# A change to a kernel

A Trainium2 kernel in raw Bass. Each change is traced through the code before it is run; then its result is given, and at the end why.

## The inputs

The reference program's inputs, by name, type and shape:

~~~text
x: float32 [32, 64, 128]
ctx_1024: float32 [32, 64, 128]
fside_BxSx3_0: float32 [32, 64, 3]
L0_attn_gain: float32 []
L0_attn_w_q: float32 [128, 128]
L0_attn_w_k: float32 [128, 128]
L0_attn_w_v: float32 [128, 128]
L0_attn_w_o: float32 [128, 128]
L0_xattn_Wq: float32 [128, 128]
L0_xattn_bq: float32 [128]
L0_xattn_Wk: float32 [128, 128]
L0_xattn_bk: float32 [128]
L0_xattn_Wv: float32 [128, 128]
L0_xattn_bv: float32 [128]
L0_xattn_Wo: float32 [128, 128]
L0_xattn_bo: float32 [128]
L0_ffn_w_gate: int32 [384, 128]
L0_ffn_w_up: int32 [384, 128]
L0_ffn_w_down: int32 [128, 384]
L1_attn_w_q: float32 [128, 128]
L1_attn_s_q: float32 []
L1_attn_b_q: float32 [128]
L1_attn_w_k: float32 [128, 128]
L1_attn_s_k: float32 []
L1_attn_b_k: float32 [128]
L1_attn_w_v: float32 [128, 128]
L1_attn_s_v: float32 []
L1_attn_b_v: float32 [128]
L1_attn_w_o: float32 [128, 128]
L1_attn_s_o: float32 []
L1_attn_b_o: float32 [128]
L1_xattn_Wq: float32 [128, 128]
L1_xattn_bq: float32 [128]
L1_xattn_Wk: float32 [128, 128]
L1_xattn_bk: float32 [128]
L1_xattn_Wv: float32 [128, 128]
L1_xattn_bv: float32 [128]
L1_xattn_Wo: float32 [128, 128]
L1_xattn_bo: float32 [128]
L1_xattn_P: float32 [16, 16]
L1_ffn_w_gate: float32 [384, 128]
L1_ffn_w_up: float32 [384, 128]
L1_ffn_w_down: float32 [128, 384]
L2_attn_w_attn: float32 [128, 384]
L2_attn_w_proj: float32 [128, 128]
L2_xattn_ln_m_g: float32 [128]
L2_xattn_ln_m_b: float32 [128]
L2_xattn_ln_l_g: float32 [128]
L2_xattn_ln_l_b: float32 [128]
L2_xattn_Wq: float32 [128, 1024]
L2_xattn_Wkv: float32 [128, 2048]
L2_xattn_Wout: float32 [1024, 128]
L2_ffn_base_w: float32 [128, 128]
L2_ffn_base_b: float32 [128]
L2_ffn_lora_A: float32 [8, 128, 16]
L2_ffn_lora_B: float32 [8, 16, 128]
L2_ffn_router_w: float32 [8, 128]
L2_ffn_router_b: float32 [8]
L3_attn_Wq: float32 [128, 128]
L3_attn_Wk: float32 [128, 128]
L3_attn_Wv: float32 [128, 128]
L3_attn_conv_q: float32 [128, 4]
L3_attn_conv_k: float32 [128, 4]
L3_attn_conv_v: float32 [128, 4]
L3_attn_Wb: float32 [128, 4]
L3_attn_fir_s: float32 [128, 3]
L3_attn_fir_m: float32 [128, 15]
L3_attn_fir_l: float32 [128, 64]
L3_attn_gW1: float32 [2688, 256]
L3_attn_gb1: float32 [256]
L3_attn_gW2: float32 [256, 20]
L3_attn_gb2: float32 [20]
L3_attn_log_tau: float32 [4]
L3_attn_eps_logit: float32 [4, 5]
L3_attn_norm_w: float32 [32]
L3_attn_Wo: float32 [128, 128]
L3_xattn_Wq: float32 [128, 128]
L3_xattn_bq: float32 [128]
L3_xattn_Wk: float32 [128, 128]
L3_xattn_bk: float32 [128]
L3_xattn_Wv: float32 [128, 128]
L3_xattn_bv: float32 [128]
L3_xattn_Wo: float32 [128, 128]
L3_xattn_bo: float32 [128]
L3_ffn_router_w: float32 [128, 8]
L3_ffn_w1: float32 [8, 128, 128]
L3_ffn_w2: float32 [8, 128, 128]
L3_ffn_shared_gate_up: float32 [128, 256]
L3_ffn_shared_down: float32 [128, 128]
L3_ffn_shared_gate_w: float32 [128, 1]
~~~

## The kernel

This version passes the check below. Parts that the changes do not touch are left out, as marked.

~~~python
from contextlib import ExitStack
import numpy as np
import concourse.bass as bass
from concourse import mybir
ALU = mybir.AluOpType
ACT = mybir.ActivationFunctionType
AX = mybir.AxisListType.X
F32 = mybir.dt.float32
I32 = mybir.dt.int32
P = 128
SEQ = 64
B = 32
NTOK = B * SEQ
NT = NTOK // P
NS = 2
TS = 2
ST = TS * P
SQ = ST // SEQ
NITER = NT // (NS * TS)
H, HD = 16, 8
GR = 4
# ... lines 22 to 31 left out
def constants():
# ... lines 33 to 43 left out
    c["low1"] = (i32 == j32 + 1) & (i32 % 2 == 1)
    c["first_half"] = ((i // 32) % 2 == 0)
    c["ident32"] = (i % 32 == np.arange(32)[None, :])
# ... lines 47 to 52 stand in the diff
    c["sin_sel"] = np.pad(np.where(rows == d % 4, np.where(d < 4, -1.0, 1.0), 0.0), ((0, P - 8), (0, 0)))
    c["cos_sel"] = np.pad((rows - 4 == d % 4) * 1.0, ((0, P - 8), (0, 0)))
    k = np.arange(156)[None, :]
# ... lines 56 to 65 left out
    at, n = {}, 0
    for name, w in widths:
        at[name] = (n, w)
# ... lines 69 to 71 left out
A_W = [("L0a_gain", 1)] + [(f"L0x_{n}", w) for n, w in (("Wq", P), ("Wk", P), ("Wv", P), ("Wo", P), ("bq", 1),
# ... lines 73 to 75 left out
      [(f"L1x_{n}", w) for n, w in (("Wq", P), ("Wk", P), ("Wv", P), ("Wo", P), ("bq", 1), ("bk", 1), ("bv", 1),
       ("bo", P), ("P", H))]
RAW_W = [("L0a_w", 4 * P), ("L1f_w", 9 * P)]
# ... lines 79 to 90 stand in the diff
CW, NCW = offsets(C_W)
class Line:
    def __init__(self, sem, label, known):
        self.sem, self.label, self.known, self.made, self.n = sem, label, known, {}, 0
    def up(self, name=None):
        self.n += 1
        if name:
            assert name not in self.made, name
            self.made[name] = self.n
        return self.sem, 1
    def at(self, name):
        return self.sem, self.known.get((self.label, name), 1)
    def now(self):
        return self.sem, self.n
class Stream:
    def __init__(self, sems, label, known):
        self.pe, self.act, self.dve, self.pool = (Line(s, (label, n), known) for n, s in enumerate(sems))
# ... lines 108 to 110 left out
def bc(ap, axis, n):
    u = ap.unsqueeze(axis)
    shape = list(u.shape)
    shape[axis] = n
    return u.to_broadcast(shape)
def take_turns(programs):
    left = list(programs)
    steps = 0
    while left:
        for p in list(left):
            if next(p, "end") == "end":
# ... lines 122 to 128 stand in the diff
            return es.enter_context(nc.sbuf_tensor(name, shape, dt))
        def sem(name):
            return es.enter_context(nc.semaphore(name))
        X = sb("X", [P, NT, P])
        CT = sb("CT", [P, NTOK])
        CN = sb("CN", [P, NTOK])
# ... lines 135 to 144 stand in the diff
        MASKS = sb("MASKS", [P, 24])
        SM = sb("SM", [P, 64])
        PR5 = sb("PR5", [P, 44])
        PS = [es.enter_context(nc.psum_tensor(f"PS{s}", [P, 4, 512], F32)) for s in range(NS)]
        T, A, V, G, S = nc.tensor, nc.scalar, nc.vector, nc.gpsimd, nc.sync
        engine_names = ("pe", "act", "dve", "pool")
        main = Stream([sem(f"{e}_main") for e in engine_names], "main", known)
        streams = [Stream([sem(f"{e}_stream{s}") for e in engine_names], s, known)
                   for s in range(NS)]
        for s, st in enumerate(streams):
# ... lines 155 to 172 left out
        th = sb("th", [P, NT, 4])
# ... lines 174 to 178 left out
        def cc(name):
            o, w = CONST[name]
            return CC[:, o:o + w]
        def wa(name):
            o, w = AW[name]
            return WA[:, o:o + w]
        def wc(name):
            o, w = CW[name]
            return WC[:, o:o + w]
        ident = cc("ident")
        flat = AR[:, :, :].rearrange("p s n -> p (s n)")
        raw = flat[:, 0:NRAW]
        intw = flat[:, NRAW:NRAW + 9 * P].bitcast(I32)
        ctok = flat[:, 4096:4096 + NTOK].rearrange("p (t d) -> p t d", d=P)
        cnt = flat[:, 4096 + NTOK:4096 + 2 * NTOK].rearrange("p (t d) -> p t d", d=P)
        stat = flat[:, 8704:8704 + NSTAT]
        fs = flat[:, 14336:14336 + NT * 3].rearrange("p (t c) -> p t c", c=3)
        w4 = raw[:, 0:4 * P].rearrange("p (w d) -> p w d", d=P)
        sq4 = flat[:, 14464:14464 + 4 * P].rearrange("p (w d) -> p w d", d=P)
# ... lines 198 to 211 stand in the diff
        S.dma_start(WC[:, :], cw_d).then_inc(wc_there, 16)
        every = [main, *streams]
        names = {}
        def all_done():
            lines = [line for st in every for line in st.lines if line.n]
            for eng in (T, A, V, G, S):
                for line in lines:
                    eng.wait_ge(line.sem, line.n)
            sems = [line.sem.num for st in every for line in st.lines]
# ... lines 221 to 226 left out
        def vector_prologue():
            v, a, g = main.dve, main.act, main.pool
            V.wait_ge(ctx_there, 16)
# ... lines 230 to 232 left out
            for t in range(NT):
                V.bn_aggr(mv2[:, t, :], bn6[:, t, :]).then_inc(*v.up("ctx.var" if t == NT - 1 else None))
            V.memset(SM[:, :], 0.0).then_inc(*v.up())
            V.wait_ge(raw_there, 16)
            V.tensor_reduce(s9[:, :], w9, AX, ALU.max, apply_absolute_value=True).then_inc(*v.up())
# ... lines 238 to 402 left out
        def scalar_norm(st, k):
            yield
            A.wait_ge(*st.pe.at(f"{k}.xt"))
            A.copy(st.xt[:, :], st.ps[:, 0, 0:ST]).then_inc(*st.act.up(f"{k}.xt"))
            yield
# ... lines 408 to 414 left out
        def scalar_values(st, k, bank):
            A.wait_ge(*st.pe.at(f"{k}.values"))
            for g in range(2):
                rows = slice(64 * g, 64 * g + 64)
# ... lines 419 to 450 left out
        def tensor_weigh(st, k, AT, line, ready):
# ... lines 452 to 455 left out
            for r in range(GR):
                T.wait_ge(*line.at(f"{ready}{r}"))
                for h in range(2):
                    for q in range(SQ):
                        o = (r * SQ + q) * P + SEQ * h
                        rows = slice(64 * (q % 2), 64 * (q % 2) + 64)
# ... lines 462 to 490 left out
        def tensor_attention(st, k, w, src, mix=False, rope=False):
# ... lines 492 to 518 left out
            else:
# ... lines 520 to 523 left out
                for q in range(SQ):
                    for r in range(GR):
                        rows = slice(32 * r, 32 * r + 32)
# ... lines 527 to 540 left out
        def scalar_attention(st, k, w, masks=None, mix=None, rope=False, scale_v=1.0):
# ... lines 542 to 545 left out
            if mix is not None:
# ... lines 547 to 551 left out
                for g in range(H):
                    if g % 8 >= 5:
                        A.activation(qp[:, :, g, :], qf.rearrange("p (q t) -> p q t", q=SQ), ACT.Copy,
                                     scale=mix[:, g:g + 1]).then_inc(*a.up(f"{k}.qp{g}"))
            else:
                km = ar[:, 2 * ST:4 * ST].rearrange("p (q h t) -> p q h t", q=SQ, h=2)
                if rope:
# ... lines 559 to 562 left out
                    for n, (dst, mask) in enumerate(((qm, "parity"), (km, "pair"))):
                        A.activation(dst[:, :, 1, :], rq[:, 0, n, :].rearrange("p (q t) -> p q t", q=SQ), ACT.Copy,
                                     scale=cc(mask)[:, 1:2]).then_inc(*a.up(f"{k}.operands" if n else None))
                else:
                    for h in range(2):
                        o = masks + 4 + 2 * h
                        A.activation(km[:, :, h, :], ps[:, 2, 0:ST].rearrange("p (q t) -> p q t", q=SQ), ACT.Identity,
                                     scale=MASKS[:, o:o + 1], bias=MASKS[:, o + 1:o + 2]).then_inc(*a.up())
# ... lines 571 to 582 left out
        def vector_attention(st, k, w, masks=None, mix=None, rope=None, scale_o=1.0):
# ... lines 584 to 634 left out
        def tensor_l0_attention(st):
# ... lines 636 to 638 left out
            vt, mm = ar[:, 1024:1024 + ST], ar[:, 2048:2560]
# ... lines 640 to 649 left out
            for q in range(SQ):
                rows = slice(SEQ * (q % 2), SEQ * (q % 2) + SEQ)
# ... lines 652 to 662 left out
            for q in range(SQ):
                rows = slice(SEQ * (q % 2), SEQ * (q % 2) + SEQ)
# ... lines 665 to 813 left out
        def vector_part_a(st, i):
# ... lines 815 to 827 left out
            V.tensor_reduce(st.sc[:, 4:5], st.xt[:, :], AX, ALU.max, apply_absolute_value=True).then_inc(*v.up())
# ... lines 829 to 840 left out
        V.memset(SM[:, :], 0.0).then_inc(*main.dve.up())
        all_done()
        with nc.Fori(0, NITER) as i:
            steps = [take_turns([part(st, i) for st in streams])
# ... lines 845 to 850 stand in the diff
        TH = [flat[:, 13312 + 1536 * n:14848 + 1536 * n].rearrange("p (k n) -> p k n", k=3) for n in range(2)]
        NC = 4
        CH = NTOK // NC
        XY = mybir.AxisListType.XY
        bank = [PS[n // 4][:, n % 4, :] for n in range(8)]
        def chunk(t, c):
            return t[:, :, c * CH:(c + 1) * CH]
        def tensor_scale(name, col, after=None):
            p, v = main.pe, main.dve
            if after:
                T.wait_ge(*v.at(f"{after}.scale"))
            T.wait_ge(*v.at(f"{name}.most"))
            T.transpose(bank[7][0:1, 0:P], col, ident).then_inc(*p.up(f"{name}.row"))
            T.wait_ge(*v.at(f"{name}.top"))
            T.matmul(bank[7][:, P:P + 1], lhsT=cc("one_row")[0:1, :], rhs=top[:, :], start=True, stop=True).then_inc(
                *p.up(f"{name}.top"))
        def vector_scale(name, dst, factor=None):
            p, v = main.pe, main.dve
            V.wait_ge(*p.at(f"{name}.row"))
            V.tensor_reduce(top[:, :], bank[7][0:1, 0:P], AX, ALU.max).then_inc(*v.up(f"{name}.top"))
# ... lines 871 to 893 left out
            tensor_scale("up", AM[:, 9:10])
# ... lines 895 to 951 left out
        def vector_l1_ffn():
# ... lines 953 to 1008 left out
            V.tensor_scalar(CN[:, :], CN[:, :], wc("L2x_mg"), wc("L2x_mb"), ALU.mult, ALU.add).then_inc(*v.up())
# ... lines 1010 to 1018 left out
        def scalar_prepare_c():
            a = main.act
            A.wait_ge(wc_there, 16)
            A.activation(PR5[:, 4:24], wc("L3a_eps"), ACT.Tanh, scale=0.5).then_inc(*a.up("paths.tanh"))
            A.activation(SM[:, 0:4], wc("L3a_tau"), ACT.Abs).then_inc(*a.up())
            A.wait_ge(*a.now())
            A.activation(SM[:, 0:4], SM[:, 0:4], ACT.Exp, scale=-1.0).then_inc(*a.up())
            A.wait_ge(*a.now())
            A.activation(SM[:, 0:4], SM[:, 0:4], ACT.Ln, bias=1.0).then_inc(*a.up("paths.log"))
        def vector_prepare_c():
            a, v, ta = main.act, main.dve, SM[:, 0:4]
            V.wait_ge(*a.at("paths.log"))
            V.scalar_tensor_tensor(ta, wc("L3a_tau"), 0.0, ta, ALU.max, ALU.add).then_inc(*v.up())
            V.tensor_scalar(PR5[:, 4:24], PR5[:, 4:24], 0.1, 0.1, ALU.mult, ALU.add).then_inc(*v.up())
            V.wait_ge(*v.now())
            V.tensor_scalar(ta, ta, 0.5, None, ALU.add).then_inc(*v.up())
            V.tensor_reduce(PR5[:, 28:32], PR5[:, 4:24].rearrange("p (h c) -> p h c", c=5), AX, ALU.add).then_inc(*v.up())
# ... lines 1036 to 1044 stand in the diff
        def tensor_l2_attention(st):
            k, ps, ar = "L2a", st.ps, st.ar
            w = wc("L2a_w")
            dst = ar[:, 1024:2048].rearrange("p (k q h t) -> p k q h t", k=2, q=SQ, h=2)
            yield from tensor_norm(st, k)
            T.wait_ge(*st.act.at(f"{k}.xt"))
# ... lines 1051 to 1058 left out
            for q in range(SQ):
                for r in range(GR):
                    rows = slice(32 * r, 32 * r + 32)
# ... lines 1062 to 1073 left out
        def scalar_l2_attention(st):
            k, ps, ar, a = "L2a", st.ps, st.ar, st.act
            lo, f = ar[:, 0:512], ar[:, 512:1024]
# ... lines 1077 to 1082 left out
            for h in range(2):
                A.activation(dst[:, 1, :, h, :], f[:, ST:2 * ST].rearrange("p (q t) -> p q t", q=SQ), ACT.Copy,
                             scale=cc("pair")[:, h:h + 1]).then_inc(*a.up(f"{k}.keys" if h else None))
# ... lines 1086 to 1091 left out
        def vector_l2_attention(st):
            k, ps, ar, v = "L2a", st.ps, st.ar, st.dve
            lo, f = ar[:, 0:512], ar[:, 512:1024]
# ... lines 1095 to 1127 left out
        def tensor_l2_cross(st):
# ... lines 1129 to 1139 left out
            for half in range(TS):
                k = f"L2x{half}"
                q0 = 2 * half
                kvt = st.kvt[:, q0:q0 + 2, :]
# ... lines 1144 to 1199 left out
        def scalar_l2_cross(st):
# ... lines 1201 to 1206 left out
            A.activation(st.kvt[:, :, SEQ:KV2], ps[:, 0, 0:ST].rearrange("p (q t) -> p q t", q=SQ), ACT.Identity,
                         scale=wc("L2x_lg"), bias=wc("L2x_lb")).then_inc(*a.up("L2x.latents"))
# ... lines 1209 to 1301 left out
                V.tensor_tensor(ties, ties, bc(cc("before").rearrange("p (e j) -> p e j", e=NE), 1, TS),
                                ALU.mult).then_inc(*v.up())
# ... lines 1304 to 1307 left out
        def tensor_l2_ffn(st):
            k, ps, ar = "L2f", st.ps, st.ar
            ws = ar[:, 0:ST].rearrange("p (j n) -> p j n", j=TS)
            wt = ar[:, ST:2 * ST]
# ... lines 1312 to 1342 left out
        def vector_l2_ffn(st):
# ... lines 1344 to 1363 left out
            V.tensor_reduce(mx, lg, AX, ALU.add).then_inc(*v.up())
# ... lines 1365 to 1369 left out
            V.tensor_tensor(lg, lg, bc(mx, 2, NE), ALU.mult).then_inc(*v.up())
# ... lines 1371 to 1381 left out
        def pool_l2_ffn(st):
            k = "L2f"
            yield from pool_norm(st, k)
            G.tensor_tensor(st.xb[:, :, :], st.x[:, :, :], bc(wc("L2f_bb"), 1, TS), ALU.add).then_inc(
# ... lines 1386 to 1403 stand in the diff
                    return ar[:, D0 + base + 256 * k:D0 + base + 256 * k + 256].rearrange("p (n k) -> p n k", k=32)
                self.gram, self.g32 = blocks(0, 1280), blocks(1, 1280)
# ... lines 1406 to 1414 left out
        def tensor_l3_attention(st):
            k, ps, sc, d = "L3a", st.ps, st.sc, Delta(st)
            p, a, v = st.pe, st.act, st.dve
            def products(name, bank, lhs, rhs, pair=0):
                for n in range(8):
                    for b, rows in enumerate(d.quarters):
                        src = d.quarters[b ^ pair]
                        m = T.matmul(ps[rows, bank, n * 32:(n + 1) * 32], lhsT=lhs[src, n, :], rhs=rhs(src, n),
                                     start=True, stop=True)
# ... lines 1424 to 1436 stand in the diff
                for j in range(TS):
                    m = T.matmul(ps[:, 2, 16 + (n * TS + j) * 4:16 + (n * TS + j) * 4 + 4],
# ... lines 1439 to 1450 stand in the diff
                        t0, t1 = j * P + 32 * b, j * P + 32 * (b ^ 1 if b % 2 == 0 else b)
                        for o, t in ((0, t0), (64, t1)):
                            T.matmul(ps[rows, h, o + j * 32:o + j * 32 + 32], lhsT=d.k_t[feats, t0:t0 + 32],
                                     rhs=d.k_t[feats, t:t + 32], start=True, stop=True)
# ... lines 1455 to 1463 left out
            T.wait_ge(*a.at(f"{k}.g32"))
            for n in range(1, 5):
# ... lines 1466 to 1471 stand in the diff
                else:
# ... lines 1473 to 1478 stand in the diff
            products(f"{k}.z", 1, d.g32, lambda src, n: d.yv[src, n, :], pair=1)
            yield
            T.wait_ge(*v.at(f"{k}.z"))
            products(f"{k}.w", 2, d.ttc, lambda src, n: d.zv[src, n, :])
            yield
            T.wait_ge(*v.at(f"{k}.w"))
            for n in range(8):
                for g in range(2):
                    rows = slice(64 * g, 64 * g + 64)
                    m = T.matmul(ps[rows, 0, n * 32:(n + 1) * 32], lhsT=d.lt[rows, n, :], rhs=d.wv[rows, n, :],
# ... lines 1489 to 1499 stand in the diff
                m = T.transpose(ps[0:80, 0, j * P:(j + 1) * P], sc[:, 320 + 80 * j:400 + 80 * j], ident)
            m.then_inc(*p.up(f"{k}.moments"))
            yield
            T.wait_ge(*a.at(f"{k}.moments"))
# ... lines 1504 to 1523 left out
            for j in range(TS):
                m = T.matmul(ps[:, 3, ST + j * P:ST + (j + 1) * P], lhsT=st.ot[:, j * P:(j + 1) * P], rhs=wc("L3a_Wo"),
                             start=True, stop=True)
            m.then_inc(*p.up(f"{k}.out"))
            yield
# ... lines 1529 to 1557 stand in the diff
                   ps[:, :, 0:64].rearrange("p h (j k) -> p h j k", j=TS)).then_inc(*a.up(f"{k}.gc"))
            A.activation(d.g32.rearrange("p (h j) k -> p h j k", h=4),
# ... lines 1560 to 1573 stand in the diff
            yield
            A.wait_ge(*p.at(f"{k}.hidden"))
            for c in range(2):
                A.activation(d.hg[:, c * ST:(c + 1) * ST], ps[:, 1, c * ST:(c + 1) * ST], ACT.Gelu,
                             bias=wc("L3a_gb1")[:, c:c + 1]).then_inc(*a.up(f"{k}.gelu" if c else None))
# ... lines 1579 to 1584 left out
            A.square(d.sq2, d.o).then_inc(*a.up(f"{k}.mixed_squares"))
            A.wait_ge(*p.at(f"{k}.mixture_t"))
            A.copy(st.ot[:, :], ps[:, 3, 0:ST]).then_inc(*a.up(f"{k}.mixture_t"))
            yield
            yield
# ... lines 1590 to 1641 stand in the diff
                            bc(bc(cc("within"), 1, TS), 1, 4), ALU.mult).then_inc(*v.up(f"{k}.local"))
            dd8 = bc(sc[:, 48:56], 2, 32)
            V.tensor_tensor(d.pc, d.gram, bc(cc("low1"), 1, 8), ALU.mult).then_inc(*v.up())
            V.wait_ge(*v.now())
            V.tensor_tensor(d.pc, d.pc, dd8, ALU.mult).then_inc(*v.up())
            V.wait_ge(*v.now())
            V.tensor_tensor(d.tc, bc(cc("ident32"), 1, 8), d.pc, ALU.subtract).then_inc(*v.up())
# ... lines 1649 to 1660 stand in the diff
                    V.wait_ge(*v.now())
                    V.transpose(d.ttc, d.tc).then_inc(*v.up(f"{k}.inverse{n}"))
# ... lines 1663 to 1695 stand in the diff
            vector_rsqrt(v, sc[:, 112:152], raw3[:, 1, :], sc[:, 152:192])
            V.wait_ge(*v.now())
            V.tensor_tensor(stt[:, :, 3], raw3[:, 1, :], sc[:, 112:152], ALU.mult).then_inc(*v.up(f"{k}.moments"))
# ... lines 1699 to 1710 left out
            V.tensor_tensor(lg4, lg4, bc(bc(PR5[:, 0:4], 2, 5), 1, TS), ALU.mult).then_inc(*v.up())
            V.wait_ge(*v.now())
            V.tensor_reduce(mx, lh, AX, ALU.max).then_inc(*v.up())
            V.wait_ge(*v.now())
            V.tensor_tensor(lh, lh, bc(mx, 2, 5), ALU.subtract).then_inc(*v.up(f"{k}.below"))
            yield
            V.wait_ge(*a.at(f"{k}.exps"))
            V.tensor_reduce(mx, lh, AX, ALU.add).then_inc(*v.up())
# ... lines 1719 to 1725 left out
            V.tensor_tensor(lg, lg, bc(PR5[:, 4:24], 1, TS), ALU.add).then_inc(*v.up())
            V.wait_ge(*v.now())
            for j in range(TS):
# ... lines 1729 to 1734 left out
                V.tensor_reduce(d.o[:, j * P:(j + 1) * P], prj.rearrange("p (c n) -> p n c", c=5), AX, ALU.add).then_inc(
# ... lines 1736 to 1738 left out
            V.tensor_reduce(mx, d.sq2.rearrange("p (n d) -> p n d", d=32), AX, ALU.add).then_inc(*v.up())
# ... lines 1740 to 1743 left out
            V.tensor_tensor(oh, oh, bc(sc[:, 112:120], 2, 32), ALU.mult).then_inc(*v.up())
            V.wait_ge(*v.now())
            V.tensor_tensor(oh, oh, bc(wc("L3a_nw"), 1, 8), ALU.mult).then_inc(*v.up(f"{k}.mixture"))
# ... lines 1747 to 1749 left out
                            ALU.add).then_inc(*v.up())
            yield
# ... lines 1752 to 1763 stand in the diff
                G.tensor_tensor(d.up[n], d.gram, bc(cc(f"up{2 ** n}"), 1, 8), ALU.mult).then_inc(*g.up(f"{k}.up{n}"))
            for _ in range(15):
                yield
        def tensor_l3_ffn(st):
# ... lines 1768 to 1770 left out
            T.wait_ge(*st.act.at(f"{k}.xt"))
# ... lines 1772 to 1817 left out
        def vector_l3_ffn(st):
# ... lines 1819 to 1826 left out
            th, hs, he, t4 = ar[:, 0:ST], ar[:, ST:2 * ST], ar[:, 1024:2048], ar[:, 2048:3072]
# ... lines 1828 to 1923 left out
def kernel(**inputs):
# ... lines 1925 to 1928 left out
    def rows(vec):
        return np.broadcast_to(np.reshape(vec, (1, -1)), (P, np.size(vec)))
    def col(vec):
        return np.reshape(vec, (P, 1))
    def chunks(a):
        return a.reshape(-1, P, a.shape[1]).transpose(1, 0, 2).reshape(P, -1)
# ... lines 1935 to 1938 left out
        return np.ascontiguousarray(np.concatenate(parts, axis=1))
    aw = {"L0a_gain": rows(t["L0_attn_gain"])}
    for n, src in (("L0x", "L0_xattn"), ("L1x", "L1_xattn"), ("L3x", "L3_xattn")):
# ... lines 1942 to 1949 left out
    raw = {"L0a_w": np.concatenate([t[f"L0_attn_w_{m}"] for m in "qkvo"], axis=1),
           "L1f_w": np.concatenate([chunks(t["L1_ffn_w_up"]), chunks(t["L1_ffn_w_gate"]), t["L1_ffn_w_down"]], axis=1)}
    intw = np.ascontiguousarray(np.concatenate(
        [t["L0_ffn_w_gate"].T, t["L0_ffn_w_up"].T, chunks(t["L0_ffn_w_down"].T)], axis=1))
    swap = np.arange(P) ^ 4
    cw = dict(aw)
# ... lines 1956 to 1960 left out
    cw["L2x_Wq"], cw["L2x_Wkv"], cw["L2x_Wo"] = t["L2_xattn_Wq"], t["L2_xattn_Wkv"], chunks(t["L2_xattn_Wout"])
    cw["L2f_in"] = np.concatenate([t["L2_ffn_lora_A"].transpose(1, 0, 2).reshape(P, P), t["L2_ffn_router_w"].T], axis=1)
    cw["L2f_base"], cw["L2f_B"] = t["L2_ffn_base_w"].T, t["L2_ffn_lora_B"].reshape(P, P)
    cw["L2f_bb"], cw["L2f_rb"] = rows(t["L2_ffn_base_b"]), rows(t["L2_ffn_router_b"])
# ... lines 1965 to 1972 stand in the diff
    cw["L3a_gb2"], cw["L3a_tau"], cw["L3a_eps"] = rows(a3["gb2"]), rows(a3["log_tau"]), rows(a3["eps_logit"])
    cw["L3a_nw"] = rows(a3["norm_w"])
# ... lines 1975 to 1978 left out
    cw["L3f_gu"], cw["L3f_down"] = f3["shared_gate_up"], f3["shared_down"]
    arrays = {
        "in_x": t["x"].reshape(NTOK, P), "in_ctx": t["ctx_1024"].reshape(NTOK, P),
# ... lines 1982 to 1988 stand in the diff
        nc = bacc.Bacc("TRN2", target_bir_lowering=False, num_devices=1)
        aps = [nc.dram_tensor(n, a.shape, mybir.dt.from_np(a.dtype), kind="ExternalInput").ap() for n, a in arrays.items()]
        out = nc.dram_tensor("out_0", (NTOK, P), F32, kind="ExternalOutput").ap()
        known = decoder(nc, *aps, out, known)
    r = run(nc, [arrays], core_ids=[0])
    return r.results[0]["out_0"].reshape(B, SEQ, P)
~~~

## The check

Each version is built for the chip and then run in the instruction-level simulator with its race detector on. The run must end, and the outputs must be finite and agree with the reference within bounds. A version can fail by a data race, a semaphore race, a deadlock, NaN or inf, wrong values, a read of memory that it has not written, or a refusal by the build. The simulator fills memory that was never written with NaN and refuses most reads of bytes that still belong to an earlier tile. The race detector takes semaphore waits and drains, with what follows from them, as order. Queue order serves between TensorE's matmuls and transposes, except in the row-tile case below; on another engine it does not order a compute instruction's write after an earlier compute instruction's read, whatever the distance. It also counts as data races, when nothing orders them, two engines on one PSUM bank and 32-partition quadrant, reads included; two matmuls from different row tiles of one tiling mode into one bank and quadrant; and two Pool instructions in which different Q7 cores both read or both write the same 16 partitions, the cores being counted from each operand's start partition. A wait on an engine's compute instruction covers its earlier compute instructions. Most reads of SBUF or PSUM bytes last written under another tensor's name are refused, padding included.

## Change 1, to the kernel above

~~~diff
--- before.py
+++ after.py
@@ -47,6 +47,8 @@
     c["head_bias"] = np.where(i // HD == j // HD, 0.0, -1e30)
     c["parity"] = ((i // HD) % 2 == np.arange(2)[None, :])
     c["pair"] = ((i // (2 * HD)) % 2 == np.arange(2)[None, :])
+    j64 = np.arange(64)[None, :]
+    c["short_sum"] = (i % 32 == j64 % 32) & ((i // 32 == 3) == (j64 // 32 == 0))
     c["headsel"] = (i // 32 == np.arange(4)[None, :])
     d = np.arange(P) % HD
     rows = np.arange(8)[:, None]
@@ -79,12 +81,14 @@
 C_W = [("L2a_w", 3 * P), ("L2a_Wo", P), ("L2x_mg", 1), ("L2x_mb", 1), ("L2x_lg", 1), ("L2x_lb", 1),
        ("L2x_Wq", 1024), ("L2x_Wkv", 2048), ("L2x_Wo", 1024),
        ("L2f_in", P + NE), ("L2f_base", P), ("L2f_B", P), ("L2f_bb", P), ("L2f_rb", NE),
-       ("L3a_w", 3 * P), ("L3a_Wb", 4), ("L3a_conv", 12), ("L3a_fir", 82), ("L3a_gW1", 256), ("L3a_gb1", 2),
+       ("L3a_w", 3 * P), ("L3a_Wb", 4), ("L3a_cw", 12 * P), ("L3a_gW1", 256), ("L3a_gb1", 2),
        ("L3a_gW2", 40), ("L3a_gb2", 20), ("L3a_tau", 4), ("L3a_eps", 20), ("L3a_nw", 32), ("L3a_Wo", P),
        ("L3x_Wq", P), ("L3x_Wk", P), ("L3x_Wv", P), ("L3x_Wo", P), ("L3x_bq", 1), ("L3x_bk", 1), ("L3x_bv", 1),
        ("L3x_bo", P), ("L3x_Wqp", P), ("L3x_Wkp", P), ("L3x_bqp", 1), ("L3x_bkp", 1),
        ("L3f_in", NE + 1), ("L3f_w1", NE * P), ("L3f_w2", NE * P), ("L3f_gu", 2 * P), ("L3f_down", P)]
 NSTAT = 20 * 256
+FILTERS = ((3, 0), (15, 3), (64, 18))
+NFD = 82 * 32
 CONST, NCONST = offsets(CONST_W)
 AW, NAW = offsets(A_W)
 RAW, NRAW = offsets(RAW_W)
@@ -122,7 +126,7 @@
                 left.remove(p)
         steps += 1
     return steps
-def decoder(nc, x, ctx_in, coords, const_d, aw_d, raw_d, intw_d, cw_d, stat_d, out, known):
+def decoder(nc, x, ctx_in, coords, const_d, aw_d, raw_d, intw_d, cw_d, stat_d, fd_d, out, known):
     es = ExitStack()
     with es:
         def sb(name, shape, dt=F32):
@@ -135,10 +139,11 @@
         ROT = sb("ROT", [P, 2, NTOK])
         XT = ROT[:, 0, :]
         CC = sb("CC", [P, NCONST])
-        WA = sb("WA", [P, NAW])
+        PA = sb("PA", [P, NAW + 13 * P])
+        WA, FD = PA[:, 0:NAW], PA[:, 0:NFD]
+        L0A = PA[:, NAW:NAW + 4 * P].rearrange("p (w d) -> p w d", d=P)
+        L0F = PA[:, NAW + 4 * P:NAW + 13 * P].rearrange("p (w d) -> p w d", d=P)
         WC = sb("WC", [P, NCW])
-        L0A = sb("L0A", [P, 4, P])
-        L0F = sb("L0F", [P, 9, P])
         L1F = sb("L1F", [P, 9, P])
         G1S = sb("G1S", [P, 256])
         AR = sb("AR", [P, NS, ARENA])
@@ -198,14 +203,14 @@
         w9 = raw[:, 4 * P:13 * P].rearrange("p (b k) -> p b k", k=32)
         q9 = flat[:, 15104:15104 + 9 * P].rearrange("p (b k) -> p b k", k=32)
         assert NRAW + 9 * P <= 4096
-        ctx_there, cc_there, raw_there, intw_there, wa_there, fs_there, x_there, stat_there, wc_there = (
-            sem(f"{n}_there") for n in ("ctx", "const", "raw", "intw", "wa", "coords", "x", "stat", "wc"))
+        ctx_there, cc_there, raw_there, intw_there, wa_there, fs_there, x_there, stat_there, wc_there, fd_there = (
+            sem(f"{n}_there") for n in ("ctx", "const", "raw", "intw", "wa", "coords", "x", "stat", "wc", "fd"))
         out_written = sem("out_written")
         S.dma_start(ctok, ctx_in.rearrange("(t p) d -> p t d", p=P)).then_inc(ctx_there, 16)
         S.dma_start(CC[:, :], const_d).then_inc(cc_there, 16)
         S.dma_start(raw, raw_d).then_inc(raw_there, 16)
         S.dma_start(intw, intw_d).then_inc(intw_there, 16)
-        S.dma_start(WA[:, :], aw_d).then_inc(wa_there, 16)
+        S.dma_start(WA, aw_d).then_inc(wa_there, 16)
         S.dma_start(fs, coords.rearrange("(t p) c -> p t c", p=P)).then_inc(fs_there, 16)
         S.dma_start(X[:, :, :], x.rearrange("(t p) d -> p t d", p=P)).then_inc(x_there, 16)
         S.dma_start(stat, stat_d).then_inc(stat_there, 16)
@@ -845,6 +850,7 @@
                      for part in (tensor_part_a, scalar_part_a, vector_part_a, pool_part_a)]
             assert len(set(steps)) == 1, steps
             all_done()
+        S.dma_start(FD, fd_d).then_inc(fd_there, 16)
         U = flat[:, 0:6144].rearrange("p (k n) -> p k n", k=3)
         Gt = flat[:, 6144:12288].rearrange("p (k n) -> p k n", k=3)
         XQ = [flat[:, 12288 + 512 * n:12800 + 512 * n] for n in range(2)]
@@ -1036,9 +1042,15 @@
             V.wait_ge(*v.now())
             V.reciprocal(PR5[:, 0:4], ta).then_inc(*v.up())
             V.tensor_scalar(PR5[:, 24:28], PR5[:, 28:32], -1.0, 1.0, ALU.mult, ALU.add).then_inc(*v.up())
+        def pool_prepare_c():
+            G.wait_ge(wc_there, 16)
+            for n in range(3):
+                w4c = wc("L3a_cw")[:, 4 * n * P:4 * (n + 1) * P].rearrange("p (k c) -> p k c", k=4)
+                G.tensor_tensor(w4c, w4c, bc(wc("L3a_w")[:, n * P:(n + 1) * P], 1, 4), ALU.mult).then_inc(*main.pool.up())
         tensor_l1_ffn()
         scalar_l1_ffn()
         scalar_prepare_c()
+        pool_prepare_c()
         vector_l1_ffn()
         vector_prepare_c()
         all_done()
@@ -1386,18 +1398,19 @@
                 *st.pool.up(f"{k}.xb"))
             for _ in range(3):
                 yield
-        FILTERS = ((3, 0), (15, 3), (64, 18))
-        TAPS = [(tap, n) for tap in range(64) for n in range(3) if tap < FILTERS[n][0]]
         class Delta:
             def __init__(self, st):
                 ar, sc, ps, D0 = st.ar, st.sc, st.ps, 3072
-                self.s3, self.fir = ar[:, 0:768], ar[:, 768:1536]
-                self.q_t, self.k_t, self.v_t = (ar[:, k * ST:(k + 1) * ST] for k in range(3))
+                self.s3 = ar[:, 0:768]
+                self.q_t, self.k_t = (ar[:, k * ST:(k + 1) * ST] for k in range(2))
+                self.xtp = st.kvt[:, :, 0:SEQ + 3]
+                self.fir = [ar[:, o:o + 512] for o in (D0 + 2560, D0 + 3072, D0 + 3584, 768)]
+                self.early_squares = ar[:, D0 + 2560:D0 + 3584]
                 self.paths = ar[:, 1536:2816].rearrange("p (j c n) -> p j c n", j=TS, c=5)
                 self.bv = ar[:, 2816:3072].rearrange("p (j n) -> p j n", j=TS)
-                self.cb = ar[:, D0:D0 + 804].rearrange("p (n t) -> p n t", t=SEQ + 3)
                 self.acc, self.th = ar[:, D0 + 804:D0 + 1572], ar[:, D0 + 1572:D0 + 2340]
                 self.vp = ar[:, D0 + 5120:D0 + 5120 + SQ * 127].rearrange("p (q t) -> p q t", q=SQ)
+                self.v_t = self.vp[:, :, 63:127]
                 self.beta, self.dd, self.br = (sc[:, o:o + 8].rearrange("p (h j) -> p h j", j=TS) for o in (8, 48, 56))
                 self.ss, self.rr = (sc[:, o:o + 16].rearrange("p (k h j) -> p k h j", k=2, j=TS) for o in (16, 32))
                 def blocks(k, base):
@@ -1424,13 +1437,19 @@
                 m.then_inc(*p.up(name))
             yield from tensor_norm(st, k)
             T.wait_ge(*a.at(f"{k}.xt"))
+            T.wait_ge(*st.pool.at(f"{k}.padded"))
             for n in range(3):
-                T.matmul(ps[:, n // 2, (n % 2) * ST:(n % 2 + 1) * ST], lhsT=wc("L3a_w")[:, n * P:(n + 1) * P],
-                         rhs=st.xt[:, :], start=True, stop=True)
+                for tap in range(4):
+                    o = (4 * n + tap) * P
+                    m = T.matmul(ps[:, n // 2, (n % 2) * ST:(n % 2 + 1) * ST], lhsT=wc("L3a_cw")[:, o:o + P],
+                                 rhs=d.xtp[:, :, tap:tap + SEQ], start=(tap == 0), stop=(tap == 3))
+                if n:
+                    m.then_inc(*p.up(f"{k}.{'qkv'[n]}"))
+            T.wait_ge(*a.at(f"{k}.xt_tokens"))
             for j in range(TS):
                 m = T.matmul(ps[:, 2, j * 4:j * 4 + 4], lhsT=st.xt[:, j * P:(j + 1) * P], rhs=wc("L3a_Wb"),
                              start=True, stop=True)
-            m.then_inc(*p.up(f"{k}.qkv"))
+            m.then_inc(*p.up(f"{k}.beta"))
             yield
             T.wait_ge(*a.at(f"{k}.squares"))
             for n in range(2):
@@ -1439,12 +1458,31 @@
                                  lhsT=d.acc[:, n * ST + j * P:n * ST + (j + 1) * P], rhs=cc("headsel"),
                                  start=True, stop=True)
             m.then_inc(*p.up(f"{k}.norms"))
-            for j in range(TS):
-                m = T.transpose(ps[:, 3, j * P:(j + 1) * P], d.v_t[:, j * P:(j + 1) * P], ident)
+            T.wait_ge(*v.at(f"{k}.twice_v"))
+            for j in range(TS):
+                m = T.transpose(ps[:, 3, j * P:(j + 1) * P], d.s3[:, 512 + j * P:512 + (j + 1) * P], ident)
             m.then_inc(*p.up(f"{k}.v_tokens"))
-            yield
-            T.wait_ge(*a.at(f"{k}.path4"))
-            T.wait_ge(*v.at(f"{k}.bv"))
+            T.wait_ge(fd_there, 16)
+            T.wait_ge(*a.at(f"{k}.v"))
+            T.wait_ge(*v.at(f"{k}.norms"))
+            T.wait_ge(*a.at(f"{k}.path_v"))
+            def tap_blocks(n, tap, c, o, first, last):
+                K, at = FILTERS[n]
+                for r, rows in enumerate(d.quarters):
+                    mm = T.matmul(ps[32 * c:32 * c + 32, r, o:o + ST], lhsT=FD[rows, (at + tap) * 32:(at + tap) * 32 + 32],
+                                  rhs=d.vp[rows, :, 64 - K + tap:128 - K + tap], start=first, stop=last)
+                return mm
+            for g in range(16):
+                for c in range(4):
+                    tap_blocks(2, 4 * g + c, c, 0, g == 0, g == 15)
+            for g in range(5):
+                for c in range(3):
+                    m = tap_blocks(1, 3 * g + c, c, ST, g == 0, g == 4)
+                if g < 3:
+                    tap_blocks(0, g, 3, ST, g == 0, g == 2)
+            m.then_inc(*p.up(f"{k}.fir"))
+            yield
+            T.wait_ge(*a.at(f"{k}.fir3"))
             for j in range(TS):
                 for h, feats in enumerate(d.quarters):
                     for b, rows in enumerate(d.quarters):
@@ -1466,6 +1504,16 @@
                 T.wait_ge(*st.pool.at(f"{k}.up{n}"))
                 T.wait_ge(*v.at(f"{k}.inverse{n - 1}"))
                 products(f"{k}.up{n}", 0, d.up[n], lambda src, n: d.tc[src, n, :])
+                if n == 1:
+                    for j in range(TS):
+                        short = ps[:, 3 - j, ST * j:ST * j + ST].rearrange("p (f n) -> p f n", f=2)
+                        for r in range(GR):
+                            T.matmul(short[:, :, 32 * r:32 * r + 32], lhsT=d.fir[r][:, ST + j * P:ST + (j + 1) * P],
+                                     rhs=cc("short_sum"), start=True, stop=True)
+                            o = ST + j * P + 32 * r
+                            m = T.matmul(ps[:, 3, o:o + 32], lhsT=d.fir[r][:, j * P:(j + 1) * P], rhs=cc("ident32"),
+                                         start=True, stop=True)
+                    m.then_inc(*p.up(f"{k}.filtered"))
                 T.wait_ge(*v.at(f"{k}.scaled{n}"))
                 if n < 4:
                     products(f"{k}.step{n}", 1, d.ttc, lambda src, n: d.pc[src, n, :])
@@ -1473,6 +1521,7 @@
                     products(f"{k}.step{n}", 2, d.pc, lambda src, n: d.ttc[src, n, :])
                 yield
             T.wait_ge(*v.at(f"{k}.inverse4"))
+            T.wait_ge(*v.at(f"{k}.bv"))
             products(f"{k}.y", 0, d.ttc, lambda src, n: d.bv[src, n % TS, 32 * (n // TS):32 * (n // TS) + 32])
             yield
             T.wait_ge(*v.at(f"{k}.y"))
@@ -1489,11 +1538,6 @@
                                  start=True, stop=True)
             m.then_inc(*p.up(f"{k}.delta"))
             yield
-            T.wait_ge(*v.at(f"{k}.path3"))
-            for j in range(TS):
-                for n in range(3):
-                    m = T.transpose(ps[:, j, n * P:(n + 1) * P], d.fir[:, n * ST + j * P:n * ST + (j + 1) * P], ident)
-            m.then_inc(*p.up(f"{k}.filtered"))
             yield
             T.wait_ge(*v.at(f"{k}.moments"))
             for j in range(TS):
@@ -1529,29 +1573,31 @@
         def scalar_l3_attention(st):
             k, ps, sc, d = "L3a", st.ps, st.sc, Delta(st)
             p, a, v, g = st.pe, st.act, st.dve, st.pool
-            yield from scalar_norm(st, k)
-            A.wait_ge(*p.at(f"{k}.qkv"))
+            yield
+            A.wait_ge(*p.at(f"{k}.xt"))
+            A.copy(d.xtp[:, :, 3:SEQ + 3], ps[:, 0, 0:ST].rearrange("p (q t) -> p q t", q=SQ)).then_inc(*a.up(f"{k}.xt"))
+            A.copy(st.xt[:, :], ps[:, 0, 0:ST]).then_inc(*a.up(f"{k}.xt_tokens"))
+            yield
+            A.wait_ge(*p.at(f"{k}.k"))
+            A.activation(d.th[:, 0:512], ps[:, 0, :], ACT.Tanh, scale=0.5).then_inc(*a.up(f"{k}.tanh_qk"))
+            A.wait_ge(*p.at(f"{k}.v"))
+            A.activation(d.th[:, 512:768], ps[:, 1, 0:ST], ACT.Tanh, scale=0.5).then_inc(*a.up(f"{k}.tanh_v"))
+            A.wait_ge(*p.at(f"{k}.beta"))
             A.activation(d.beta.rearrange("p h j -> p j h"), ps[:, 2, 0:8].rearrange("p (j h) -> p j h", h=4), ACT.Tanh,
                          scale=0.5).then_inc(*a.up(f"{k}.beta"))
+            yield
+            A.wait_ge(*v.at(f"{k}.twice_qk"))
+            A.square(d.acc[:, 0:512], d.s3[:, 0:512]).then_inc(*a.up(f"{k}.squares"))
+            A.wait_ge(*v.at(f"{k}.twice_v"))
             A.wait_ge(*g.at(f"{k}.padded"))
-            A.copy(d.cb[:, 0:8, 3:SEQ + 3], ps[:, 0, :].rearrange("p (n t) -> p n t", t=SEQ)).then_inc(*a.up())
-            A.copy(d.cb[:, 8:12, 3:SEQ + 3], ps[:, 1, 0:ST].rearrange("p (n t) -> p n t", t=SEQ)).then_inc(
-                *a.up(f"{k}.projected"))
-            A.wait_ge(*a.now())
-            for n in range(3):
-                A.activation(d.acc[:, n * ST:(n + 1) * ST].rearrange("p (q t) -> p q t", q=SQ),
-                             d.cb[:, 4 * n:4 * n + 4, 0:SEQ], ACT.Copy, scale=wc("L3a_conv")[:, 4 * n:4 * n + 1]).then_inc(
-                    *a.up(f"{k}.tap{n}"))
-            A.wait_ge(*v.at(f"{k}.convolved"))
-            A.activation(d.th, d.acc, ACT.Tanh, scale=0.5).then_inc(*a.up(f"{k}.tanh"))
-            yield
-            A.wait_ge(*v.at(f"{k}.twice_silu"))
-            A.activation(d.s3, d.s3, ACT.Copy, scale=0.5).then_inc(*a.up(f"{k}.silu"))
-            A.wait_ge(*a.now())
-            A.square(d.acc[:, 0:512], d.s3[:, 0:512]).then_inc(*a.up(f"{k}.squares"))
+            A.activation(d.v_t, d.s3[:, 512:768].rearrange("p (q t) -> p q t", q=SQ), ACT.Copy, scale=0.5).then_inc(
+                *a.up(f"{k}.v"))
             A.wait_ge(*p.at(f"{k}.v_tokens"))
-            for j in range(TS):
-                A.copy(d.paths[:, j, 4, :], ps[:, 3, j * P:(j + 1) * P]).then_inc(*a.up(f"{k}.path4" if j else None))
+            A.activation(d.paths[:, :, 3, :], ps[:, 3, 0:ST].rearrange("p (j n) -> p j n", j=TS), ACT.Copy,
+                         scale=0.5).then_inc(*a.up(f"{k}.path_v"))
+            A.wait_ge(*p.at(f"{k}.fir"))
+            for r in range(GR):
+                A.copy(d.fir[r], ps[:, r, :]).then_inc(*a.up(f"{k}.fir{r}"))
             yield
             A.wait_ge(*p.at(f"{k}.grams"))
             A.copy(d.gram.rearrange("p (h j) k -> p h j k", h=4),
@@ -1560,14 +1606,20 @@
                          ps[:, :, 64:128].rearrange("p h (j k) -> p h j k", j=TS), ACT.Copy,
                          scale=cc("first_half")).then_inc(*a.up(f"{k}.g32"))
             yield
-            for _ in range(8):
-                yield
             A.wait_ge(*p.at(f"{k}.filtered"))
-            for j in range(TS):
-                A.copy(d.paths[:, j, 0:3, :], ps[:, j, 0:3 * P].rearrange("p (c n) -> p c n", c=3)).then_inc(
-                    *a.up(f"{k}.paths{j}"))
+            A.copy(d.paths[:, 0, 0:3, :], ps[:, 3, 0:3 * P].rearrange("p (f n) -> p f n", f=3)).then_inc(*a.up())
+            A.copy(d.paths[:, 1, 2, :], ps[:, 3, 3 * P:4 * P]).then_inc(*a.up())
+            A.copy(d.paths[:, 1, 0:2, :], ps[:, 2, ST:2 * ST].rearrange("p (f n) -> p f n", f=2)).then_inc(
+                *a.up(f"{k}.filtered"))
             A.wait_ge(*a.now())
-            A.square(d.pr, st.ar[:, 1536:2816]).then_inc(*a.up(f"{k}.path_squares"))
+            A.square(d.early_squares.rearrange("p (j n) -> p j n", j=TS), d.paths[:, :, 0:4, :].rearrange(
+                "p j c n -> p j (c n)")).then_inc(*a.up(f"{k}.early_squares"))
+            yield
+            for _ in range(7):
+                yield
+            A.wait_ge(*v.at(f"{k}.path_delta"))
+            A.square(d.pr[:, 0:ST].rearrange("p (j n) -> p j n", j=TS), d.paths[:, :, 4, :]).then_inc(
+                *a.up(f"{k}.path_squares"))
             yield
             A.wait_ge(*p.at(f"{k}.moments"))
             A.copy(d.sT, ps[0:80, 0, 0:ST]).then_inc(*a.up(f"{k}.moments"))
@@ -1590,52 +1642,32 @@
         def vector_l3_attention(st):
             k, ps, sc, d = "L3a", st.ps, st.sc, Delta(st)
             p, a, v, g = st.pe, st.act, st.dve, st.pool
-            at_tap = [0, 0, 0]
-            def taps(lo, hi):
-                V.wait_ge(*g.at(f"{k}.v_padded"))
-                for tap, n in TAPS[lo:hi]:
-                    K, o = FILTERS[n]
-                    f4 = d.fir[:, n * ST:(n + 1) * ST].rearrange("p (q t) -> p q t", q=SQ)
-                    src = d.vp[:, :, 64 - K + tap:128 - K + tap]
-                    wt = wc("L3a_fir")[:, o + tap:o + tap + 1]
-                    if tap == 0:
-                        V.tensor_scalar(f4, src, wt, None, ALU.mult).then_inc(*v.up())
-                    else:
-                        V.wait_ge(v.sem, at_tap[n])
-                        V.scalar_tensor_tensor(f4, src, wt, f4, ALU.mult, ALU.add).then_inc(*v.up())
-                    at_tap[n] = v.n
             yield from vector_norm(st, k)
+            V.wait_ge(*a.at(f"{k}.tanh_qk"))
+            V.scalar_tensor_tensor(d.s3[:, 0:512], d.th[:, 0:512], 1.0, ps[:, 0, :], ALU.add, ALU.mult).then_inc(
+                *v.up(f"{k}.twice_qk"))
+            V.wait_ge(*a.at(f"{k}.tanh_v"))
+            V.scalar_tensor_tensor(d.s3[:, 512:768], d.th[:, 512:768], 1.0, ps[:, 1, 0:ST], ALU.add, ALU.mult).then_inc(
+                *v.up(f"{k}.twice_v"))
+            yield
             V.wait_ge(*a.at(f"{k}.beta"))
             V.tensor_scalar(d.beta, d.beta, 0.5, 0.5, ALU.mult, ALU.add).then_inc(*v.up())
-            V.wait_ge(*a.at(f"{k}.projected"))
-            for n in range(3):
-                o4 = d.acc[:, n * ST:(n + 1) * ST].rearrange("p (q t) -> p q t", q=SQ)
-                V.wait_ge(*a.at(f"{k}.tap{n}"))
-                for tap in range(1, 4):
-                    if tap > 1:
-                        V.wait_ge(*v.now())
-                    V.scalar_tensor_tensor(o4, d.cb[:, 4 * n:4 * n + 4, tap:tap + SEQ],
-                                           wc("L3a_conv")[:, 4 * n + tap:4 * n + tap + 1], o4, ALU.mult,
-                                           ALU.add).then_inc(*v.up(f"{k}.convolved" if n == 2 and tap == 3 else None))
-            yield
-            V.wait_ge(*a.at(f"{k}.tanh"))
-            V.scalar_tensor_tensor(d.s3, d.th, 1.0, d.acc, ALU.add, ALU.mult).then_inc(*v.up(f"{k}.twice_silu"))
             V.wait_ge(*p.at(f"{k}.norms"))
             V.tensor_scalar(d.ss.rearrange("p k h j -> p k j h"), ps[:, 2, 16:32].rearrange("p (k j h) -> p k j h", k=2, h=4),
-                            1e-6, None, ALU.add).then_inc(*v.up())
+                            4e-6, None, ALU.add).then_inc(*v.up(f"{k}.norms"))
+            V.wait_ge(*v.now())
             vector_rsqrt(v, sc[:, 32:48], sc[:, 16:32], sc[:, 256:272])
             V.reciprocal(d.dd, d.ss[:, 1, :, :]).then_inc(*v.up())
             V.wait_ge(*v.now())
             V.tensor_tensor(d.dd, d.dd, d.beta, ALU.mult).then_inc(*v.up())
             V.tensor_tensor(d.br, d.rr[:, 1, :, :], d.beta, ALU.mult).then_inc(*v.up())
             V.wait_ge(*v.now())
-            V.wait_ge(*a.at(f"{k}.path4"))
+            V.wait_ge(*a.at(f"{k}.path_v"))
             for j in range(TS):
                 V.tensor_tensor(d.bv[:, j, :].rearrange("p (h d) -> p h d", h=4),
-                                ps[:, 3, j * P:(j + 1) * P].rearrange("p (h d) -> p h d", h=4), bc(d.br[:, :, j], 2, 32),
+                                d.paths[:, j, 3, :].rearrange("p (h d) -> p h d", h=4), bc(d.br[:, :, j], 2, 32),
                                 ALU.mult).then_inc(*v.up(f"{k}.bv" if j else None))
             yield
-            taps(0, 6)
             V.wait_ge(*a.at(f"{k}.g32"))
             V.tensor_tensor(d.lt.rearrange("p (h j) k -> p h j k", h=4),
                             ps[:, :, 128:256].rearrange("p h (j k) -> p h j k", j=TS),
@@ -1649,12 +1681,25 @@
             V.wait_ge(*v.now())
             V.transpose(d.ttc, d.tc).then_inc(*v.up(f"{k}.inverse0"))
             yield
-            done = 6
+            stt = sc[:, 320:480].rearrange("p (n s) -> p n s", s=4)
+            raw3 = sc[:, 480:600].rearrange("p (s n) -> p s n", s=3)
+            def moments(s_, c, src, **kw):
+                V.tensor_reduce(raw3[:, s_, :].rearrange("p (j n) -> p j n", j=TS)[:, :, 4 * c.start:4 * c.stop],
+                                src, AX, ALU.add, **kw).then_inc(*v.up())
+            def path_heads(c):
+                return d.paths[:, :, c, :].rearrange("p j c (h d) -> p j (c h) d", d=32)
+            early, late = slice(0, 4), slice(4, 5)
             for n in range(1, 5):
                 V.wait_ge(*p.at(f"{k}.up{n}"))
                 V.tensor_tensor(d.pc, d.bank[0], dd8, ALU.mult).then_inc(*v.up(f"{k}.scaled{n}"))
-                taps(done, done + 10)
-                done += 10
+                if n == 2:
+                    V.wait_ge(*a.at(f"{k}.filtered"))
+                    moments(0, early, path_heads(early))
+                elif n == 3:
+                    moments(2, early, path_heads(early), apply_absolute_value=True)
+                elif n == 4:
+                    V.wait_ge(*a.at(f"{k}.early_squares"))
+                    moments(1, early, d.early_squares.rearrange("p (j n d) -> p j n d", j=TS, d=32))
                 V.wait_ge(*p.at(f"{k}.step{n}"))
                 if n < 4:
                     V.tensor_tensor(d.tc, d.tc, d.bank[1], ALU.subtract).then_inc(*v.up())
@@ -1663,33 +1708,26 @@
                 else:
                     V.tensor_tensor(d.ttc, d.ttc, d.bank[2], ALU.subtract).then_inc(*v.up(f"{k}.inverse4"))
                 yield
-            taps(done, done + 10)
             V.wait_ge(*p.at(f"{k}.y"))
             V.tensor_copy(d.yv, d.bank[0]).then_inc(*v.up(f"{k}.y"))
             yield
-            taps(done + 10, done + 18)
             V.wait_ge(*p.at(f"{k}.z"))
             V.tensor_tensor(d.zv, d.bank[1], dd8, ALU.mult).then_inc(*v.up(f"{k}.z"))
             yield
-            taps(done + 18, done + 26)
             V.wait_ge(*p.at(f"{k}.w"))
             V.tensor_tensor(d.wv, d.yv, d.bank[2], ALU.subtract).then_inc(*v.up(f"{k}.w"))
             yield
-            taps(done + 26, len(TAPS))
             V.wait_ge(*p.at(f"{k}.delta"))
             for j in range(TS):
-                V.tensor_tensor(d.paths[:, j, 3, :].rearrange("p (h d) -> p h d", h=4),
+                V.tensor_tensor(d.paths[:, j, 4, :].rearrange("p (h d) -> p h d", h=4),
                                 ps[:, 0, 0:256].rearrange("p (h j d) -> p h j d", h=4, j=TS)[:, :, j, :],
-                                bc(d.rr[:, 0, :, j], 2, 32), ALU.mult).then_inc(*v.up(f"{k}.path3" if j else None))
-            yield
-            stt = sc[:, 320:480].rearrange("p (n s) -> p n s", s=4)
-            raw3 = sc[:, 480:600].rearrange("p (s n) -> p s n", s=3)
-            V.wait_ge(*a.at(f"{k}.paths1"))
-            V.wait_ge(*v.now())
-            V.tensor_reduce(raw3[:, 0, :], d.p4, AX, ALU.add).then_inc(*v.up())
-            V.tensor_reduce(raw3[:, 2, :], d.p4, AX, ALU.add, apply_absolute_value=True).then_inc(*v.up())
+                                bc(d.rr[:, 0, :, j], 2, 32), ALU.mult).then_inc(*v.up(f"{k}.path_delta" if j else None))
+            yield
+            V.wait_ge(*v.now())
+            moments(0, late, path_heads(late))
+            moments(2, late, path_heads(late), apply_absolute_value=True)
             V.wait_ge(*a.at(f"{k}.path_squares"))
-            V.tensor_reduce(raw3[:, 1, :], d.pr.rearrange("p (n d) -> p n d", d=32), AX, ALU.add).then_inc(*v.up())
+            moments(1, late, d.pr[:, 0:ST].rearrange("p (j n d) -> p j n d", j=TS, d=32))
             V.wait_ge(*v.now())
             for s in range(3):
                 V.tensor_scalar(stt[:, :, s], raw3[:, s, :], 1.0 / 32, None, ALU.mult).then_inc(*v.up())
@@ -1752,12 +1790,10 @@
         def pool_l3_attention(st):
             k, d, g = "L3a", Delta(st), st.pool
             G.wait_ge(*st.dve.at("L2f.x"))
-            G.memset(d.cb[:, :, 0:3], 0.0).then_inc(*g.up())
+            G.memset(d.xtp[:, :, 0:3], 0.0).then_inc(*g.up())
             G.memset(d.vp[:, :, 0:63], 0.0).then_inc(*g.up(f"{k}.padded"))
             yield from pool_norm(st, k)
             yield
-            G.wait_ge(*st.act.at(f"{k}.silu"))
-            G.tensor_copy(d.vp[:, :, 63:127], d.v_t.rearrange("p (q t) -> p q t", q=SQ)).then_inc(*g.up(f"{k}.v_padded"))
             yield
             G.wait_ge(*st.act.at(f"{k}.gc"))
             for n in range(1, 5):
@@ -1965,8 +2001,14 @@
     a3 = {n[len("L3_attn_"):]: v for n, v in t.items() if n.startswith("L3_attn_")}
     cw["L3a_w"] = np.concatenate([a3["Wq"], a3["Wk"], a3["Wv"]], axis=1)
     cw["L3a_Wb"], cw["L3a_Wo"] = a3["Wb"], a3["Wo"]
-    cw["L3a_conv"] = np.concatenate([a3["conv_q"], a3["conv_k"], a3["conv_v"]], axis=1)
-    cw["L3a_fir"] = np.concatenate([a3["fir_s"], a3["fir_m"], a3["fir_l"]], axis=1)
+    cw["L3a_cw"] = rows(np.stack([a3[f"conv_{n}"].T for n in "qkv"]))
+    fir = np.concatenate([a3["fir_s"], a3["fir_m"], a3["fir_l"]], axis=1)
+    fd = np.zeros((P, fir.shape[1], 32), np.float32)
+    fd[np.arange(P), :, np.arange(P) % 32] = fir
+    path = [0, 1, 2, 4, 3]
+    gates = a3["gW1"][P:].reshape(5, -1, 256)[path].reshape(-1, 256)
+    a3["gW2"] = a3["gW2"].reshape(256, 4, 5)[:, :, path].reshape(256, 20)
+    a3["gb2"], a3["eps_logit"] = (a3[n].reshape(4, 5)[:, path] for n in ("gb2", "eps_logit"))
     cw["L3a_gW1"] = a3["gW1"][0:P]
     cw["L3a_gb1"] = a3["gb1"].reshape(2, P).T
     cw["L3a_gW2"] = chunks(a3["gW2"])
@@ -1982,7 +2024,7 @@
         "in_coords": t["fside_BxSx3_0"].reshape(NTOK, 3),
         "in_const": np.ascontiguousarray(np.concatenate(list(constants().values()), axis=1)),
         "in_aw": pack(aw, A_W), "in_raw": pack(raw, RAW_W), "in_intw": intw, "in_cw": pack(cw, C_W),
-        "in_stat": np.ascontiguousarray(chunks(a3["gW1"][P:])),
+        "in_stat": np.ascontiguousarray(chunks(gates)), "in_fd": fd.reshape(P, NFD),
     }
     known = {}
     for _ in range(2):
~~~

### Trace

1. Hunks in order.
 - constants: adds `short_sum`, 64 columns.
 - `C_W`: `L3a_conv` (12) and `L3a_fir` (82) give way to `L3a_cw` (1536). `FILTERS` and `NFD` = 2624 become globals.
 - `decoder`: gains `fd_d`.
 - Tensors: `WA`, `L0A` and `L0F` become views of `PA`, and `FD` overlays its first 2624 columns.
 - Semaphore `fd_there` is added. `S.dma_start(FD, fd_d)` follows the part-a loop.
 - `pool_prepare_c` multiplies `L3a_cw` in place.
 - `Delta`: `xtp` on `st.kvt`; four `fir` buffers; `early_squares`; `v_t` inside `vp`.
 - Tensor L3a: convolution as four accumulated matmuls into banks 0 and 1; names `k`, `v`, `beta`; FIR through row and column tiles in banks 0 to 3; `filtered` at n == 1.
 - Scalar L3a: two copies out of bank 0, split tanh, `fir0..3`, early path copies and squares.
 - Vector L3a: taps removed, moments split. Pool: pads `xtp`, drops `v_padded`.
 - Host: packs `L3a_cw` and `fd`, and permutes the paths.

2. Shapes of the overlay. `PA` has NAW + 1664 columns and `FD` needs 2624, so NAW must be at least 960. `A_W` shows four weights and a `bo` of 128 for L0x (640) and again for L1x (640), which is already above 960. WC grows by 1536 - 94 = 1442 columns, about 5.6 KiB. The total cannot be formed, because the left-out widths and ARENA are not printed.

3. `FD` over `WA`: does the DMA overwrite bytes still being read? `all_done()` in the loop makes S wait on every line, and the DMA is issued after it. Whether a later L1 FFN line still reads `wa(...)` is left out. T waits `fd_there` at 16 before using FD. The view and the DMA both live under the name PA.

4. `pool_prepare_c`: for n = 0, `w4c` is columns 0:512 viewed as (4, 128), multiplied by `L3a_w[:, 0:128]` broadcast over 4 taps. Host order is (n, tap, channel), so block (4n + tap) matches `o = (4 * n + tap) * P`. All operands are in SBUF, which Pool may reach. The following `all_done()` orders the result before T.

5. Start of L3a on TensorE and ScalarE. ScalarE now issues:
`A.wait_ge(*p.at(f"{k}.xt"))`,
`A.copy(d.xtp[:, :, 3:SEQ + 3], ps[:, 0, 0:ST]...)` with `xt`, say count a,
`A.copy(st.xt[:, :], ps[:, 0, 0:ST])` with `xt_tokens`, count a + 1.
Both read bank 0, columns 0 to 255, on all partitions.
TensorE issues `T.wait_ge(*a.at(f"{k}.xt"))`, which is met at a, then `T.wait_ge(*st.pool.at(f"{k}.padded"))`, then for n = 0, tap = 0 a matmul to `ps[:, 0 // 2, 0:256]`, start=True.

6. Question: what orders that matmul after the second copy? The wait at count a covers the first copy and what preceded it, not the later one. `padded` is a Pool memset that follows `L2f.x` and has no link to `xt_tokens`. The line `T.wait_ge(*a.at(f"{k}.xt_tokens"))` stands after all twelve convolution matmuls, before the `L3a_Wb` matmul. So TensorE may write bank 0, columns 0 to 255, while ScalarE reads the same bytes for `st.xt`. This is both an unordered write after read and a shared bank and quadrant; the Trainium skill's page "PSUM — Partial Sum Buffer" says a TensorE write beside a ScalarE read in one bank and quadrant is a collision the chip does not arbitrate. In the old code there was one copy, and the `xt` wait covered it. No printed line closes this.

7. The rest of the convolution. q closes before k starts in bank 0, so k's start clears only bits of a finished group. `p.k` then lets ScalarE read the whole of bank 0 while T writes bank 1 for v, which is another bank. `beta` goes to bank 2. VectorE reads bank 0 after `tanh_qk`, so ScalarE is done with it; bank 1 likewise after `tanh_v`.

8. FIR tiles. Row tile r writes only bank r (`ps[32c:32c+32, r, ...]`), so no two row tiles meet in one bank. First trip g = 0, c = 0..3 starts quadrants 0..3 at columns 0:256; last trip is g = 15, tap 63. Then filter 1 (c 0..2, 15 taps) and filter 0 (c = 3, 3 taps) start in columns 256:512 after the long groups have ended. Sources span 64 - K + tap to 128 - K + tap: for K = 64, 0 to 64 up to 63 to 127, inside the 127 width. Bank readers are covered by `twice_v`, `a.v`, `v.norms` and `path_v`.

9. `filtered` at n == 1. j = 0 writes bank 3, 0:256; j = 1 writes bank 2, 256:512; long blocks take bank 3, 256:512. `short_sum` column block 0 picks quarter 3 (filter 0) and block 1 picks quarters 0 to 2. Earlier readers of banks 2 and 3 are covered by `g32` and `inverse0`. Step 4 writes bank 2 after `inverse3`, and VectorE waited `a.filtered` at n == 2 before that, so ScalarE's copies are ordered. `early_squares` (5632:6656) overlays `fir[0]` and `fir[1]`, and ScalarE waits `p.filtered` first. Whether left-out `Delta` blocks overlap 5632:7168 is not printed.

10. Scaling. s3 is twice silu, so squares are four times larger and 4e-6 matches. `rr` halves and path v carries 0.5, so `bv` and `dd` stay consistent with the doubled gram. Path order delta last is matched by `path` [0, 1, 2, 4, 3] in the gates, `gW2`, `gb2` and `eps_logit`.

11. Weighing. Arithmetic and the FIR banks hold on the printed lines. The unordered pair in step 6 lies on the straight path of both streams, with no wait that could join the two by another route. It should be met as a data race between ScalarE's `xt_tokens` read and the first q matmul on bank 0. The space total and the left-out overlaps are weaker doubts.

Verdict before the run: it fails with a data race (chance of passing: 7 in 100).

### Result

The version failed with a data race.

~~~text
PsumBankConflict: PSUM bank conflict (core 0): PE WRITE(PS0) and the earlier Activation READ(PS0) both use PSUM bank 0, partitions 0-31, and nothing orders them: the earlier instruction is Activation instruction #611 and engine PE is only synchronized with Activation instructions through #610.
Prior Instruction I-5202 : ACT TensorCopy out=[dt.float32@xt0_set:[[256, 128], [1, 256]]] in=[dt.float32@PS0_set:[[2048, 128], [1, 256]]]  update:S[act_stream0]++1
Current Instruction I-3042 :  PE Matmult wait:S[pool_stream0]>=13 out=[dt.float32@PS0_set:[[2048, 128], [1, 256]]] in=[dt.float32@kvt0_set:[[512, 128], [128, 4], [1, 64]], dt.float32@WC_set+5528:[[10908, 128], [1, 128]]] start_tensor_calc=True stop_tensor_calc=False tile_size=(128, 128) tile_position=(0, 0) 
~~~

## Trying a fix

Step 6 found this fault. Activation instruction #611 is the `xt_tokens` copy out of bank 0, and #610, all that PE is ordered after, is the `xt` copy. The PE Matmult, waiting on `pool_stream0` >= 13, is the first q tap. It has to wait for `xt_tokens`.

~~~diff
--- before.py
+++ after.py
@@ -1437,5 +1437,5 @@
                 m.then_inc(*p.up(name))
             yield from tensor_norm(st, k)
-            T.wait_ge(*a.at(f"{k}.xt"))
+            T.wait_ge(*a.at(f"{k}.xt_tokens"))
             T.wait_ge(*st.pool.at(f"{k}.padded"))
             for n in range(3):
@@ -1446,5 +1446,4 @@
                 if n:
                     m.then_inc(*p.up(f"{k}.{'qkv'[n]}"))
-            T.wait_ge(*a.at(f"{k}.xt_tokens"))
             for j in range(TS):
                 m = T.matmul(ps[:, 2, j * 4:j * 4 + 4], lhsT=st.xt[:, j * P:(j + 1) * P], rhs=wc("L3a_Wb"),
~~~

The wait for `xt_tokens` covers both copies, so the first q tap follows each read of bank 0, and the later `L3a_Wb` matmul stays covered. Both copies need only the transposes, so no cycle of waits arises, and no count or space changes. The build and the earlier L1 work already passed. The remaining doubt is a later fault that this one hid, above all a left-out `Delta` block over the `fir` buffers. Chance of passing: 84 in 100.

The patched version passed the check.

The run confirms that waiting for `xt_tokens` before the first q tap removes the conflict, and that no further fault shows in the check; the patched version was not run on a chip. The patch cures the fault. It gives up the overlap of the `xt_tokens` copy with the q taps, which shared bank 0 and so was the fault itself. Moving the wait keeps the `L3a_Wb` matmul covered by queue order behind it.

## Why change 1 failed

The rule is in the message and the check: a PE write and an ACT read in one bank and quadrant must be ordered. The PSUM page states it for the chip.

In the passing kernel `scalar_norm` made one copy, and its increment was the one TensorE waited for.

A chip could be harmed: by the PSUM page such accesses, when they overlap, raise `PSUM_COLLISION` and the reader mostly gets wrong data; here the matmul may also overwrite the values first.

The trace in hindsight. The trace's verdict was right. Step 6 decided it: "The wait at count a covers the first copy and what preceded it, not the later one".

Step 10 says "the doubled gram"; `d.k_t` holds doubled keys, so the gram is four times as large, which `dd`, with the reciprocal of a fourfold `ss`, matches.

Step 2 took a `bo` of 128 for L0x from a left-out line; the printed widths, at least 512 for L0x and 640 for L1x, still exceed 960. Step 3 left later `wa(...)` reads open and step 9 the unprinted `Delta` blocks. The patched version's pass, with the same overlays, settles both, and the space total, for the check.

To carry over. When one copy out of a PSUM bank becomes two with separate increments, check that the next write by another engine to the same bank and quadrant is ordered after both, by a wait for the last or by another route; a wait for the first does not cover the second.
